# A change to a kernel

A Trainium2 kernel in Tile. Each change is traced through the code before it is run; then its result is given, and at the end why.

## The inputs

From the reference program:

~~~python
kernel_name = 'mk_adaln_d2_jaxref_r8_9ab8e8'
~~~

The reference program's inputs, by name, type and shape:

~~~text
L0_attn_x: float32 [2, 512, 512]
L0_attn_wq: float32 [512, 512]
L0_attn_wk: float32 [512, 128]
L0_attn_wv: float32 [512, 128]
L0_attn_wo: float32 [512, 512]
L0_ffn_A_w: float32 [512, 512]
L0_ffn_B_w: float32 [512, 512]
L0_ffn_Wq_w: float32 [16, 512]
L0_ffn_keys: float32 [64, 16]
L0_c: float32 [2, 512]
L0_wmod: float32 [512, 3072]
L1_attn_codes_attn: int32 [4, 512, 512]
L1_attn_scales_attn: float32 [4, 512, 8]
L1_attn_codes_gu: int32 [2, 1792, 512]
L1_attn_scales_gu: float32 [2, 1792, 8]
L1_attn_codes_down: int32 [512, 1792]
L1_attn_scales_down: float32 [512, 28]
L1_attn_lora_A_h: float32 [6, 16, 512]
L1_attn_lora_A_down: float32 [16, 1792]
L1_attn_lora_B_attn: float32 [4, 512, 16]
L1_attn_lora_B_gu: float32 [2, 1792, 16]
L1_attn_lora_B_down: float32 [512, 16]
L1_ffn_gate_q: int32 [1792, 512]
L1_ffn_gate_absmax: float32 [14336]
L1_ffn_up_q: int32 [1792, 512]
L1_ffn_up_absmax: float32 [14336]
L1_ffn_down_q: int32 [512, 1792]
L1_ffn_down_absmax: float32 [14336]
L1_c: float32 [2, 512]
L1_wmod: float32 [512, 3072]
~~~

## The kernel

This version passes the check below. Parts that the changes do not touch are left out, as marked.

~~~python
from contextlib import ExitStack
import numpy as np
import concourse.bass as bass
import concourse.tile as tile
from concourse import mybir
from concourse.masks import make_identity
from concourse._compat import with_exitstack
F32 = mybir.dt.float32
F32R = mybir.dt.float32r
BF16 = mybir.dt.bfloat16
I32 = mybir.dt.int32
AF = mybir.ActivationFunctionType
ALU = mybir.AluOpType
AX = mybir.AxisListType
PSUM = bass.MemoryType.PSUM
P = 128
D = 512
S = 512
KC = D // P
NB = 2
M = 1792
MC = M // P
NEG = -3.0e38
PAGES = {"a": 4, "b": 2, "c": 2, "e": 2}
NH = 7
NE = 4
NS = 4
LAG = 2
LEAD = 16
BEHIND = 2
FIRST = 4
NORM = (2, 5, 8, 12, 15, 17)
OUT0 = 62
THIRD = ((12, 14), (27, 29), (42, 44))
GU_V = False
AHEAD = 3
H_V = True
CHAINS = {
    "T": [
        ("T", 0.11966442316770554, -0.7024359107017517),
        ("A", 1.0, -0.35479098558425903),
        ("A", 1.0, -0.4242580533027649),
        ("A", 1.0, -0.23911428451538086),
        ("A", 1.0, -0.023302946239709854),
        ("U", 0.009608079679310322),
        ("A", 1.0, -0.09708293527364731),
        ("U", 0.02706592157483101),
        ("A", 1.0, -0.05876602977514267),
        ("U", 0.003400718793272972),
        ("A", 2.1011836528778076, -0.02460188791155815),
        ("K", 0.01657155342400074, 0.06300874799489975),
    ],
# ... lines 53 to 66 left out
FUNCS = {"S": AF.Sin, "T": AF.Tanh, "A": AF.Abs}
@with_exitstack
def adaln_kernel(ctx: ExitStack, tc: tile.TileContext, io: dict, out: bass.AP):
    nc = tc.nc
    cst = ctx.enter_context(tc.tile_pool(name="cst", bufs=1))
    xp = ctx.enter_context(tc.tile_pool(name="xp", bufs=1))
    wk = ctx.enter_context(tc.tile_pool(name="wk", bufs=2))
    hp = ctx.enter_context(tc.tile_pool(name="hp", bufs=1))
    w8 = ctx.enter_context(tc.tile_pool(name="w8", bufs=1))
    dqa = ctx.enter_context(tc.tile_pool(name="dqa", bufs=1))
    dr = ctx.enter_context(tc.tile_pool(name="dr", bufs=2, space=bass.MemoryType.DRAM))
    mid = ctx.enter_context(ExitStack())
    mg = mid.enter_context(tc.tile_pool(name="mg", bufs=1, side="right"))
    latt = ctx.enter_context(ExitStack())
    psp = [latt.enter_context(tc.tile_pool(name="ps", bufs=1, space=PSUM))]
    BANKS = {}
# ... lines 83 to 85 left out
    def pair_of(i, name):
        return psp[0].tile([P, 2, 512], F32, tag=f"pp{i}", name=name, bufs=1)
    def pair(name):
        i = next(i for i in turns if i in allowed)
        turns.remove(i)
        turns.append(i)
        return pair_of(i, name)
    def bank(name, tag="pp"):
        if len(psp) > 1:
            return psp[-1].tile([P, 512], F32, tag=f"s{tag}", name=name, bufs=BANKS[tag])
        if tag == "w":
            return psp[0].tile([P, 512], F32, tag="av", name=name, bufs=2)
        halves = spare if tag == "x" else half
        if not halves:
            p_ = pair_of(2, name) if tag == "x" else pair(name)
            halves.extend([p_[:, 1, :], p_[:, 0, :]])
        return halves.pop()
    apool = [None, "page_a", PAGES["a"]]
    def page(tag, name):
        if tag == "a":
            return apool[0].tile([P, D], F32, tag=apool[1], name=name, bufs=apool[2])
        return wk.tile([P, D], F32, tag=f"page_{tag}", name=name, bufs=PAGES[tag])
    def hpage(name):
        return hp.tile([P, S], F32R, tag="h", name=name, bufs=16)
    class Ring:
        def __init__(self, shape, dtype, tag, n, pool):
            self.shape, self.dtype, self.tag = shape, dtype, tag
            self.parts, self.at = [(pool, n)], 0
        def more(self, pool, n):
            self.parts.append((pool, n))
            self.at = 0
        def __call__(self, name):
            i = self.at % sum(n for _, n in self.parts)
            self.at += 1
            for j, (pool, n) in enumerate(self.parts):
                if i < n:
                    return pool.tile(self.shape, self.dtype, tag=f"{self.tag}{j}", name=name, bufs=n)
                i -= n
    wtile = Ring([P, KC, D], F32R, "w8", 4, w8)
    vtile = Ring([P, 1024], F32, "v", 2, dqa)
    ident = cst.tile([P, P], F32, name="ident")
    make_identity(nc, ident)
    idhalf = cst.tile([P, 2, P], BF16, name="idhalf")
    mask_h = cst.tile([P, 2, P], BF16, name="mask_h")
    nc.gpsimd.memset(idhalf, 0.0)
    nc.gpsimd.memset(mask_h, 0.0)
    for gg in range(2):
        for r in range(2):
            rows = slice(64 * gg, 64 * gg + 64)
            nc.gpsimd.affine_select(idhalf[rows, r, :], idhalf[rows, r, :], pattern=[[-1, P]], compare_op=ALU.not_equal, fill=1.0, base=64 * r, channel_multiplier=1)
            nc.gpsimd.affine_select(mask_h[rows, r, :], mask_h[rows, r, :], pattern=[[-1, P]], compare_op=ALU.is_ge, fill=NEG, base=64 * r, channel_multiplier=1)
    nhalf = cst.tile([P, 1], F32, name="nhalf")
    nc.gpsimd.memset(nhalf, -0.5)
    cbias = {n: cst.tile([P, len(c)], F32, name=f"cbias{n}") for n, c in CHAINS.items()}
    for n, c in CHAINS.items():
        for i, o in enumerate(c):
            if o[0] in FUNCS:
                nc.gpsimd.memset(cbias[n][:, i : i + 1], o[2])
    sel = cst.tile([P, 2], F32, name="sel")
    for b in range(2):
        nc.vector.tensor_reduce(sel[:, b : b + 1], ident.rearrange("p (j r) -> p r j", r=32)[:, b : b + 1, :], AX.X, ALU.add)
    identr = cst.tile([P, P], F32R, name="identr")
    nc.vector.tensor_copy(identr, ident)
    class Engine:
        def __init__(self, engine):
            self.engine, self.last, self.on = engine, None, False
        def __getattr__(self, name):
            def call(*args, **kw):
                m = getattr(self.engine, name)(*args, **kw)
                if self.on:
                    if self.last is not None:
                        tc.add_manual_dep(m.ins, self.last.name, mybir.DependencyInfo(mybir.DependencyClass.NoSync, mybir.DependencyReason.DATA), reason="order of attention's rounds")
                    self.last = m.ins
                return m
            return call
    act, vec, gp, sp = engines = [Engine(e) for e in (nc.scalar, nc.vector, nc.gpsimd, nc.sync)]
    def ordered(on):
        for e in engines:
            e.on, e.last = on, None
    def split(src, hi, lo, vector=False):
        if vector:
            vec.tensor_copy(hi, src)
        else:
            act.copy(hi, src)
        vec.tensor_tensor(lo, src, hi, ALU.subtract)
    def mm3(dst, ah, al, bh, bl, start=True, stop=True, matmul=nc.tensor.matmul):
        matmul(dst, ah, bh, start=start, stop=False)
        matmul(dst, ah, bl, start=False, stop=False)
        matmul(dst, al, bh, start=False, stop=stop)
    chain = [None]
    def pin(m):
        if chain[0] is not None:
            tc.add_manual_dep(m.ins, chain[0].name, mybir.DependencyInfo(mybir.DependencyClass.NoSync, mybir.DependencyReason.DATA), reason="order of the two passes and of what is made beside")
        chain[0] = m.ins
    def pinned(*args, **kw):
        pin(nc.tensor.matmul(*args, **kw))
    def pinned_transpose(*args):
        pin(nc.tensor.transpose(*args))
    def finish(gen):
        while True:
            try:
                next(gen)
            except StopIteration as e:
                return e.value
    def run(*gens):
        gens = list(gens)
        while gens:
            for g_ in list(gens):
                if next(g_, StopIteration) is StopIteration:
                    gens.remove(g_)
    def some(gen, n):
        for _ in range(n):
            if next(gen, StopIteration) is StopIteration:
                return
            yield
    sct = []
    def mods_start():
        for layer in range(2):
            ct = wk.tile([P, KC, 2], F32, name=f"ct{layer}", bufs=1)
            sp.dma_start(ct, io[f"L{layer}_c"])
            sct.append(ct)
    def mods_of(layer, pool):
        sc = pool.tile([P, KC, 32], F32, name=f"sc{layer}", bufs=1)
        gp.memset(sc, 0.0)
        gp.tensor_copy(sc[:, :, 0:2], sct[layer])
        sct[layer] = sc
    GROUPS = (((0, 2), (0, 3), (0, 4), (0, 5)), ((1, 0), (1, 1), (1, 2)), ((1, 3), (1, 4), (1, 5)))
    wmods, strips = {}, {}
    def mods_ss(wms):
        ss = cst.tile([P, 2, KC, 2], F32, name="ss0a")
# ... lines 216 to 226 left out
    def load_group(g):
        wmods[g] = []
        for k in range(KC):
            wm = wtile(f"wm{g}{k}").rearrange("p k n -> p (k n)")[:, 0 : D * len(GROUPS[g])].bitcast(F32)
            sp.dma_start(wm, io[f"wmod{g}"][k])
            wmods[g].append(wm)
            yield
    def group(g, ss_of):
        n = 32 * len(GROUPS[g])
        pm = bank(f"pm{g}", "x")
        for k in range(KC):
            for i, (layer, _) in enumerate(GROUPS[g]):
                pinned(pm[32 * i : 32 * i + 32, :], sct[layer][:, k, :], wmods[g][k][:, i * D : (i + 1) * D], start=(k == 0), stop=(k == KC - 1), tile_position=(0, 32 * i), skip_group_check=True)
        strip = mg.tile([P, D], F32, name=f"strip{g}")[0:n, :]
        act.activation(strip, pm[0:n, :], AF.Copy, scale=2.0)
        yield
        pf = bank(f"pf{g}", "x")
        for k in range(KC):
            pinned_transpose(pf[:, k * P : k * P + n], strip[:, k * P : (k + 1) * P], ident[0:n, 0:n])
        yield
        for i, ss, which in ss_of:
            vec.tensor_scalar(ss[:, which], pf.rearrange("p (k i r) -> p k i r", k=KC, i=4)[:, :, i, 0:2], 0.5, float(which), ALU.mult, ALU.add)
        mag = page("e", f"mag{g}")[0:n, :]
        vec.scalar_tensor_tensor(mag, strip, -1.0, strip, ALU.mult, ALU.max)
        yield
        vec.tensor_scalar(strip, strip, 0.0, 0.5, ALU.is_ge, ALU.subtract)
        yield
        vec.scalar_tensor_tensor(strip, mag, 0.5, strip, ALU.max, ALU.mult)
        strips[g] = strip
        yield
    grows = {}
    def gate_row(g):
        n = 32 * len(GROUPS[g])
        grows[g] = dr.tile([n, D], F32, name=f"grow{g}", bufs=1)
        sp.dma_start(grows[g], strips[g])
    def gate(g, i, at):
        gts = [xp.tile([P, D], F32, tag=f"gate{at}{b}", name=f"gate{g}{i}{b}") for b in range(NB)]
        for b in range(NB):
            sp.dma_start(gts[b], grows[g][32 * i + b : 32 * i + b + 1, :].to_broadcast([P, D]))
        return gts
    def layernorm_T(b, ss, tag, transpose=nc.tensor.transpose, bk="pp", keep=None):
        st = wk.tile([P, 4, 6], F32, tag="st", name=f"st{tag}{b}")
        mv = wk.tile([P, 4, 2], F32, tag="mv", name=f"mv{tag}{b}")
# ... lines 270 to 272 left out
        rs = wk.tile([P, 4], F32, tag="rs", name=f"rs{tag}{b}")
# ... lines 274 to 292 left out
    nres = [0]
    def residual(t, pd, gate):
        nres[0] += 1
        tmp = page("e", f"rt{nres[0]}")
        vec.tensor_tensor(tmp, pd, gate, ALU.mult)
        gp.tensor_tensor(xt[t], xt[t], tmp, ALU.add)
# ... lines 299 to 313 left out
    def load_codes(codes_ap, name):
        c_t = ctile(f"c{name}")
        sp.dma_start(c_t, codes_ap)
        return c_t
    def dequant(codes_ap, scales_ap, name, chain):
        c_t = load_codes(codes_ap, name)
        s_t = stile(f"s{name}")
        for r in range(2):
            sp.dma_start(s_t[64 * r : 64 * r + 64, :], scales_ap[r : r + 1, :].to_broadcast([64, 1024]))
        v = yield from table(c_t, name, chain)
        vec.scalar_tensor_tensor(v, v, -1.0, s_t, ALU.max, ALU.mult)
        return v
    def load_w(name, n, dst=None, stage=None):
        src = io[name].rearrange("(k p) n -> p k n", p=P)
        wh, wl = dst or (wtile(f"wh_{name}"), wtile(f"wl_{name}"))
        if n == D:
            for i in range(2):
                f = stage(f"w_{name}{i}") if stage else vtile(f"w_{name}{i}").rearrange("p (a n) -> p a n", a=2)
                sp.dma_start(f, src[:, 2 * i : 2 * i + 2, :])
                for j in range(2):
                    split(f[:, j, :], wh[:, 2 * i + j, :], wl[:, 2 * i + j, :])
        else:
            f = page("c", f"w_{name}")[:, 0 : KC * n].rearrange("p (k n) -> p k n", k=KC)
            sp.dma_start(f, src)
            split(f, wh, wl)
        return wh, wl
    def merged(pool, late, matmul):
        wsum = pool.tile([P, 2 * D], F32, name="wsum")
        sn = pool.tile([P, 2, 3, 16], F32, name="sn")
        sp.dma_start(sn, io["scales_qkv"])
        vec.tensor_scalar_mul(sn, sn, 1.0 / 3.0)
        def lora(name, n, a, b):
            ab = pool.tile([P, 2, D], F32, tag="lab", name=f"lab{name}", bufs=1)
            at, bt = ab[0:n, 0, :], ab[0:n, 1, :]
            sp.dma_start(at, a)
            sp.dma_start(bt, b)
            return at, bt
        def lora_a(hf):
            la, lb = lora(f"a{hf}", 48, io["A_qkv"], io["B_qkvT"])
            vec.tensor_scalar_mul(lb, lb, 1.0 / 3.0)
            return la, lb
        def early_units():
            units = [("a", j) for j in range(3)] + [("o", hf) for hf in range(2)]
            for n, (kind, j) in enumerate(units):
# ... lines 358 to 361 left out
                if n + 1 < len(units):
                    k_, j_ = units[n + 1]
                    sp.dma_start(codes, io["codes_qkv"][j_, 0] if k_ == "a" else io["codes_o"][j_])
                if kind == "a":
                    scaled(v, 0, j)
                    yield
                    if j:
                        vec.tensor_tensor(wsum, wsum, v, ALU.add)
                        yield
                else:
                    s_t = early_v()
                    for r in range(2):
                        sp.dma_start(s_t[64 * r : 64 * r + 64, :], io["scales_o"][j][r : r + 1, :].to_broadcast([64, 1024]))
                    yield
                    yield
                    vec.scalar_tensor_tensor(v, v, -1.0, s_t, ALU.max, ALU.mult)
                    vos.append(v)
                    yield
                yield "unit"
        def scaled(v, hf, j):
            v3 = v.rearrange("p (c w) -> p c w", c=16)
            vec.scalar_tensor_tensor(v3, v3, -1.0, sn[:, hf, j, :].unsqueeze(2).to_broadcast([P, 16, 64]), ALU.max, ALU.mult)
        def late_unit(j):
            c_t = stile(f"c{j}1").bitcast(I32) if j == 1 else ctile(f"c{j}1")
            sp.dma_start(c_t, io["codes_qkv"][j, 1])
            v = yield from table(c_t, f"a{j}1", "T", None if j else wsum)
            scaled(v, 1, j)
            yield
            if j:
                vec.tensor_tensor(wsum, wsum, v, ALU.add)
                yield
        def late_units():
            gens, rest = [late_unit(0), late_unit(1)], [late_unit(2)]
            while gens:
                for g_ in list(gens):
                    if next(g_, StopIteration) is StopIteration:
                        gens.remove(g_)
                        gens += rest
                        rest = []
                yield
        def half_a(hf, la, lb, tag):
            wah, wal = [late().tile([P, KC, 256], F32R, tag=f"wa{o}", name=f"wa{o}{hf}", bufs=1) for o in range(2)]
            for mm in range(2):
                pl = bank(f"pl{hf}{mm}", tag)
                for i in range(2):
                    mcc = 2 * mm + i
                    matmul(pl[:, 256 * i : 256 * i + 256], lb[:, mcc * P : (mcc + 1) * P], la[:, 256 * hf : 256 * hf + 256], start=True, stop=True)
                vv = wsum[:, mm * D : (mm + 1) * D]
                vec.tensor_tensor(vv, vv, pl, ALU.add)
            split(wsum.rearrange("p (m i) -> p m i", m=4), wah, wal)
            yield
            return wah, wal
        def product(hf, wah, wal):
            for ii in range(2):
                i = 2 * hf + ii
                pm_ = bank(f"pmt{i}", "B")
                for m in range(KC):
                    mm3(pm_, wah[:, m, ii * P : (ii + 1) * P], wal[:, m, ii * P : (ii + 1) * P], woh[:, m, :], wol[:, m, :], m == 0, m == KC - 1, matmul)
                    if m == 0:
                        matmul(pm_[:, i * P : (i + 1) * P], identr, identr, start=False, stop=False, skip_group_check=True)
                split(pm_, mt[0][:, i, :], mt[1][:, i, :])
                yield
        vos = []
        la, lb = lora_a(0)
        yield from early_units()
        a0 = yield from half_a(0, la, lb, "B")
        a3, b3 = lora("o", 16, io["A_o"], io["B_oT"])
        woh, wol = wtile("woh"), wtile("wol")
        for hf, v in enumerate(vos):
            for mm in range(2):
                mcc = 2 * hf + mm
# ... lines 433 to 438 left out
        la, lb = lora_a(1)
        yield from product(0, *a0)
        yield from late_units()
        a1 = yield from half_a(1, la, lb, "B")
        yield from product(1, *a1)
    mt = []
    l0p = latt.enter_context(tc.tile_pool(name="l0p", bufs=1, side="right"))
    ap_ = latt.enter_context(tc.tile_pool(name="at", bufs=2, side="right"))
    apool[0] = l0p
    def etile(name):
        return ap_.tile([P, 2, 512], F32, tag="E", name=name, bufs=NE)
    def qtile(i):
        return ap_.tile([P, 4, S], F32R, tag=f"QS{i}", name=f"QS{i}", bufs=1)
    mods_start()
    xt = []
    def load_x(b):
        for t in range(4 * b, 4 * b + 4):
            x_t = xp.tile([P, D], F32, name=f"x{t}")
            sp.dma_start(x_t, io["x"][t * P : (t + 1) * P, :])
            xt.append(x_t)
    load_x(0)
    wms0 = []
    for n in range(2):
        wms0.append([])
        for i in range(2):
            wm = etile(f"wm0_{n}{i}")
            sp.dma_start(wm, io["wmod_a"].rearrange("(k p) n -> p k n", p=P)[:, 2 * i : 2 * i + 2, n * D : (n + 1) * D])
            wms0[-1] += [wm[:, 0, :], wm[:, 1, :]]
    for ct in sct:
        act.activation(ct, ct, AF.Silu)
    for layer in range(2):
        mods_of(layer, mg)
    kv = wtile("kv").rearrange("p k (i n) -> p i k n", i=4)
    wkv = vtile("wkv").rearrange("p (a k c) -> p a k c", a=2, k=KC)
    for i, name in enumerate(("wk", "wv")):
        sp.dma_start(wkv[:, i], io[name].rearrange("(k p) n -> p k n", p=P))
        split(wkv[:, i], kv[:, 2 * i], kv[:, 2 * i + 1])
    wkk, wvv = (kv[:, 0], kv[:, 1]), (kv[:, 2], kv[:, 3])
    wq = load_w("wq", D, stage=etile)
    load_x(1)
    KSs, QSs = [], []
    for i in range(NS):
        KS = l0p.tile([P, S], F32R, name=f"KS{i}")
        gp.memset(KS.bitcast(F32), 1.0)
        KSs.append(KS)
        QSs.append(qtile(i))
    Vs, kds, qds = [], [], {}
    for b in range(NB):
        V = l0p.tile([P, 4, 8, 16, 2], F32, name=f"V{b}")
        gp.memset(V, 1.0)
        Vs.append(V)
    def inputs_of(b, matmul, transpose, bk):
        hh, hl = yield from layernorm_T(b, ssa, "a", transpose, bk)
        if b:
            bk = "x"
        def project(w, c, name):
            pq = bank(f"p{name}", bk)
            for k in range(KC):
                mm3(pq, w[0][:, k, c * P : (c + 1) * P], w[1][:, k, c * P : (c + 1) * P], hh[k], hl[k], k == 0, k == KC - 1, matmul)
                yield
            return pq
        def stacked(pq, name, scale, order):
            f = page("c", f"f{name}")
            act.activation(f, pq, AF.Copy, scale=scale)
            hl_ = hpage(f"h{name}"), hpage(f"l{name}")
            act.copy(hl_[0], f)
            yield
            vec.tensor_tensor(hl_[1], f, hl_[0], ALU.subtract)
            d = dr.tile([P, 3, S], F32, name=f"d{name}", bufs=1)
            for i, o in enumerate(order):
                sp.dma_start(d[:, i, :], hl_[o].bitcast(F32))
            return d
        kds.append((yield from stacked((yield from project(wkk, 0, f"k{b}")), f"k{b}", 1.0, (0, 1, 0))))
        qds[b, 0] = yield from stacked((yield from project(wq, 0, f"q{b}0")), f"q{b}0", 0.25, (0, 0, 1))
        if b == 0:
            load_step(0)
        pv = yield from project(wvv, 0, f"v{b}")
        vf = page("c", f"vf{b}")
        act.copy(vf, pv)
        for c in range(1, KC):
            qds[b, c] = yield from stacked((yield from project(wq, c, f"q{b}{c}")), f"q{b}{c}", 0.25, (0, 0, 1))
            if b == 0:
                load_step(c)
            if c == 1:
                pvt = bank(f"pvt{b}", bk)
                for t in range(4):
                    transpose(pvt[:, t * P : (t + 1) * P], vf[:, t * P : (t + 1) * P], ident)
                yield
                V = Vs[b]
                vec.tensor_copy(V[:, :, :, :, 0], pvt.rearrange("p (t g d) -> p t g d", t=4, g=8))
    steps = [(b, c) for b in range(NB) for c in range(KC)]
    def load_step(s, halves=(0, 1)):
        b, c = steps[s]
        for gg in halves:
            q = qds[b, c].rearrange("(h g d) s t -> g (d s) h t", g=2, d=16)[gg]
            gp.dma_start(QSs[s % NS][64 * gg : 64 * gg + 48, :, :], q)
            gp.dma_start(KSs[s % NS][64 * gg : 64 * gg + 48, :], kds[b][32 * c + 16 * gg : 32 * c + 16 * gg + 16].rearrange("d s t -> (d s) t"))
    def pass1():
        todo = []
        def turn(s, mx):
            pmx = pair(f"pmx{s}")[:, 0, :]
            pinned_transpose(pmx[0:32, 0:P], mx.rearrange("p g h t -> p (g h t)"), ident)
            mr = ap_.tile([32, P], F32R, tag="mr", name=f"mr{s}", bufs=1)
            act.activation(mr, pmx[0:32, 0:P], AF.Copy, scale=-1.0)
            for g in range(2):
                gp.dma_start(QSs[s % NS][64 * g + 48 : 64 * g + 49, :, :], mr[16 * g : 16 * g + 16, :])
        for s in range(8):
            KS, QS = KSs[s % NS], QSs[s % NS]
            mx = ap_.tile([P, 2, 4, 4], F32, tag="mx", name=f"mx{s}")
            for t in range(4):
                nk = (t + 1) * P
                per = 512 // nk
                for h0 in range(0, 4, per):
                    p1 = pair(f"p1{s}{t}{h0}")
                    pv1 = p1[:, :, 0 : per * nk].rearrange("p g (j n) -> p g j n", j=per)
                    for r in range(2):
                        for gg in range(2):
                            rows = slice(64 * gg, 64 * gg + 64)
                            pinned(pv1[:, gg, :, nk - P : nk], idhalf[rows, r, :], mask_h[rows, r, :].unsqueeze(1).to_broadcast([64, per, P]), start=(r == 0), stop=False, skip_group_check=True)
                    for j in range(per):
                        for gg in range(2):
                            rows = slice(64 * gg, 64 * gg + 48)
                            pinned(pv1[:, gg, j, :], QS[rows, h0 + j, t * P : (t + 1) * P], KS[rows, 0:nk], start=False, stop=(j == per - 1), skip_group_check=True)
                    vec.tensor_reduce(mx[:, :, h0 : h0 + per, t], pv1, AX.X, ALU.max)
                    if todo:
                        todo[0][0] -= 1
                        if not todo[0][0]:
                            turn(*todo.pop(0)[1:])
                    if (t, h0 + per) == (3, 4):
                        todo.append([BEHIND, s, mx])
                    yield
        for o in todo:
            turn(*o[1:])
            yield
    os_ = {}
    ready = []
    due = {}
    def at(n, f):
        due.setdefault(n, []).append(f)
    def pass2():
        for s in range(8):
            b, c = steps[s]
            KS, QS = KSs[s % NS], QSs[s % NS]
            num = page("a", f"num{s}")
            dd = dr.tile([8, S], F32, tag="dd", name=f"dd{s}")
            for qb in range(4):
                if qb % 2 == 0:
                    pav = psp[0].tile([P, 2, 2, P], F32, tag="av", name=f"pav{s}{qb}", bufs=2)
                for kb in range(qb + 1):
                    p2 = pair(f"p2{s}{qb}{kb}")
                    for gg in range(2):
                        rows = slice(64 * gg, 64 * gg + 49)
                        pinned(p2[:, gg, :].rearrange("p (j n) -> p j n", j=4), KS[rows, kb * P : (kb + 1) * P], QS[rows, :, qb * P : (qb + 1) * P], start=True, stop=True)
                    E = etile(f"E{s}{qb}{kb}")
                    act.activation(E, p2, AF.Exp)
                    if kb == qb:
                        dg = E.rearrange("p g (j n) -> p (g j) n", j=4)
                        gp.affine_select(dg, dg, pattern=[[0, 8], [1, P]], compare_op=ALU.is_ge, fill=0.0, base=0, channel_multiplier=-1)
                    def values(n, E=E, s=s, qb=qb, kb=kb, pav=pav, num=num, dd=dd):
                        b, c = steps[s]
                        for gg in range(2):
                            for j in range(4):
                                first_of = kb == 0 and qb % 2 == 0 and gg == 0
                                pinned(pav[32 * j : 32 * j + 32, gg, qb % 2, :], Vs[b][:, kb, 2 * c + gg].rearrange("p d x -> p (d x)"), E[:, gg, j * P : (j + 1) * P], start=first_of, stop=(kb == qb), tile_position=(0, 32 * j), skip_group_check=True)
                        if kb == qb and qb % 2:
                            q0 = (qb - 1) * P
                            av = page("b", f"av{s}{qb}").rearrange("p (g n) -> p g n", g=2)
                            act.copy(av, pav.rearrange("p g a n -> p g (a n)"))
                            sp.dma_start(dd.rearrange("(g j) t -> j g t", g=2)[:, :, q0 : q0 + 2 * P], av.rearrange("(j r) g t -> r j g t", r=32)[1])
                            for gg in range(2):
                                sp.dma_start(num[64 * gg : 64 * gg + 64, q0 : q0 + 2 * P], av.rearrange("(p x) g t -> x p g t", x=2)[0][:, gg, :])
                        if (kb, qb) == (3, 3):
                            norms[s] = norm(s, num, dd)
                            if s < 7:
                                for i in NORM:
                                    at(n + i, lambda: next(norms[s], None))
                    ready.append(values)
                    yield
    norms = {}
    def norm(s, num, dd):
        b, c = steps[s]
        rec = page("a", f"rec{s}")
        cd = ap_.tile([P, 32], F32, tag="cd", name=f"cd{s}", bufs=1)
        sp.dma_start(cd, dd.rearrange("h (a n) -> (h a) n", n=32))
        yield
        vec.reciprocal(cd, cd)
        rd = dr.tile([8, S], F32, tag="rd", name=f"rd{s}")
        sp.dma_start(rd.rearrange("h (a n) -> (h a) n", n=32), cd)
        yield
        sp.dma_start(rec, rd.unsqueeze(1).to_broadcast([8, 16, S]))
        yield
        gp.tensor_tensor(num, num, rec, ALU.mult)
        yield
        oh, ol = os_[b, c] = hpage(f"oh{s}"), hpage(f"ol{s}")
        act.copy(oh, num)
        yield
        vec.tensor_tensor(ol, num, oh, ALU.subtract)
    def out_proj(b, t, pw, k):
        oh, ol = os_[b, k]
        ts = slice(t * P, (t + 1) * P)
        mm3(pw, oh[:, ts], ol[:, ts], wo[0][:, k, :], wo[1][:, k, :], k == 0, k == KC - 1, pinned)
    def load_beside(name, wh, wl, f, cast):
        sp.dma_start(f, io[name].rearrange("(k p) n -> p k n", p=P))
        yield
        for k in range(KC):
            cast(wh[:, k, :], f[:, k, :])
            yield
            vec.tensor_tensor(wl[:, k, :], f[:, k, :], wh[:, k, :], ALU.subtract)
            yield
    def beside():
        def load(g, n):
            gen = load_group(g)
            for i in n:
                at(i, lambda: next(gen, None))
        def make(g, ss_of, n):
            gen = group(g, ss_of)
            for i in n:
                at(i, lambda: next(gen, None))
        load(0, (-8, 0, 2, 4))
        make(0, ((1, ssb, 0), (2, ssb, 1)), (12, 13, 14, 15, 16))
        load(1, (13, 15, 17, 19))
        at(19, lambda: gate_row(0))
        at(24, lambda: ga0.extend(gate(0, 0, 0)))
        at(26, lambda: gb0.extend(gate(0, 3, 1)))
        make(1, ((0, ss1a, 0), (1, ss1a, 1)), (27, 28, 29, 30, 31))
        at(34, lambda: gate_row(1))
        load(2, (28, 30, 32, 34))
        make(2, ((0, ss1b, 0), (1, ss1b, 1)), (42, 43, 44, 45, 46))
        at(49, lambda: gate_row(2))
        for name, to, n, q, cast, when in (("wo", wo, 50, 0, act.copy, (53, 54, 55, 57, 58, 60, 61, 62)), ("A_wT", wa, 60, 1, vec.tensor_copy, range(64, 72))):
            def begin(name=name, to=to, q=q, cast=cast, when=when):
                to.extend([wtile(f"wh_{name}"), wtile(f"wl_{name}")])
                gen = load_beside(name, *to, qtile(q).bitcast(F32), cast)
                next(gen)
                for i in when:
                    at(i, lambda: next(gen, None))
            at(n, begin)
        pws = {}
        for t in range(4):
            n0 = OUT0 + 4 * t + t // 2
            for k in range(KC):
                def piece(t=t, k=k):
                    if k == 0:
                        pws[t] = bank(f"pw0{t}", "x")
                    out_proj(0, t, pws[t], k)
                at(n0 + k, piece)
            at(n0 + KC, lambda t=t: residual(t, pws[t], ga0[0]))
    wo, wa, ga0, gb0 = [], [], [], []
    ssb, ss1a, ss1b = [cst.tile([P, 2, KC, 2], F32, name=f"ss{n}") for n in ("0f", "1a", "1f")]
    ssa = mods_ss(wms0)
    finish(inputs_of(0, pinned, pinned_transpose, "pp"))
    codes = ap_.tile([P, 1024], I32, name="codes", bufs=1)
    def early_v():
        return ap_.tile([P, 1024], F32, tag="early_v", name="early_v", bufs=1)
    merge = merged(mg, lambda: hkp, pinned)
    while next(merge) != "unit":
        pass
    second = inputs_of(1, pinned, pinned_transpose, "pp")
    for _ in range(5):
        next(second)
    half.clear()
    units = [1]
    def unit_part():
        if units[0] < 5 and next(merge) == "unit":
            units[0] += 1
    for n in range(-LEAD, 80):
        if n < 0 or n >= OUT0 or n % 10 in (0, 2, 3, 5, 7, 9):
            at(n, unit_part)
    beside()
    wr = mg.tile([P, KC, 32], F32, name="wr")
    keysT = mg.tile([P, 64], F32, name="keysT")
    def router_weights():
        sp.dma_start(wr, io["Wq_wT"].rearrange("(k p) n -> p k n", p=P))
        sp.dma_start(keysT, io["keysT"])
    at(55, router_weights)
    first, scores = pass1(), pass2()
    ordered(True)
    for n in range(-LEAD, 80):
        allowed[:] = [0, 1] if n < 0 or n >= OUT0 or any(a <= n <= b_ for a, b_ in THIRD) else [0, 1, 2]
        next(first, None)
        if n >= 0 and n % 10 == 0:
            next(first, None)
        if n >= 0:
            next(scores)
        if n % 10 in (0, 2) and 10 <= n <= 42:
            load_step(n // 10 + 3, (n % 10 // 2,))
        if n < 0:
            for _ in range(2):
                next(second, None)
        if n == -1:
            finish(second)
            spare.clear()
        for f in due.pop(n, ()):
            f()
        if len(ready) > LAG:
            ready.pop(0)(n)
    for n in range(80, 80 + LAG):
        for f in due.pop(n, ()):
            f()
        ready.pop(0)(n)
    for n in sorted(due):
        for f in due.pop(n):
            f()
    ordered(False)
# ... lines 743 to 745 left out
    latt.close()
    lps = ctx.enter_context(ExitStack())
    psp.append(lps.enter_context(tc.tile_pool(name="ps1", bufs=1, space=PSUM, reuse_waits="tile")))
    BANKS.update(A=4, B=4)
    mtpool = mid.enter_context(tc.tile_pool(name="mt", bufs=1, side="right", reuse_waits="tile"))
    mt += [mtpool.tile([P, KC, D], F32R, name=n) for n in ("mth", "mtl")]
    hkp = mid.enter_context(tc.tile_pool(name="hkeep", bufs=1, side="right", reuse_waits="tile"))
    apool[0] = hkp
    dqc = ctx.enter_context(tc.tile_pool(name="dqc", bufs=1, reuse_waits="tile"))
    ctile = Ring([P, 1024], I32, "codes", 1, dqc)
    stile = Ring([P, 1024], F32, "scl", 1, dqc)
    lff = mid.enter_context(ExitStack())
    fp = lff.enter_context(tc.tile_pool(name="ff", bufs=1, side="right", reuse_waits="tile"))
    lns, hks, gates, zgs, zs = {}, {}, {}, {}, {}
    def norm_f(b):
        hks[b] = []
        def keep(name):
            hks[b].append(fp.tile([P, D], F32, tag="hk", name=name, bufs=3) if hks[b] else page("b", name))
            return hks[b][-1]
        lns[b] = yield from layernorm_T(b, ssb, "f", pinned_transpose, "B", keep)
    def router(b):
        hh, hl = lns[b]
# ... lines 768 to 770 left out
        qr = page("c", f"qr{b}")
        act.copy(qr, pr)
        psr = bank(f"psr{b}", "B")
        for t in range(4):
            pinned(psr[:, 64 * t : 64 * t + 64], qr[:, t * P : (t + 1) * P], keysT, start=True, stop=True)
        sc_ = fp.tile([P, 4, 64], F32, tag="rsc", name=f"rsc{b}")
        act.copy(sc_, psr[:, 0:256].rearrange("p (t e) -> p t e", t=4))
        s2 = fp.tile([P, 4, 64], F32, tag="rs2", name=f"rs2{b}")
        s3 = fp.tile([P, 4, 64], F32, tag="rs3", name=f"rs3{b}")
        m8 = fp.tile([P, 4, 2, 8], F32, tag="m8", name=f"m8{b}")
        nm = fp.tile([P, 4], F32, tag="nm", name=f"nm{b}")
# ... lines 782 to 788 left out
        for t in range(4):
            act.activation(ex[:, t, :], sc_[:, t, :], AF.Exp, bias=nm[:, t : t + 1])
        vec.tensor_tensor(s3, s3, sc_, ALU.not_equal)
        vec.tensor_tensor(ex, ex, s3, ALU.mult)
        sm = fp.tile([P, 4], F32, tag="sm", name=f"sm{b}")
# ... lines 794 to 799 left out
    def inner(b, t, tag="A"):
        hh, hl = lns[b]
        pz = bank(f"pz{b}{t}", tag)
        for k in range(KC):
            mm3(pz, hh[k][:, t * P : (t + 1) * P], hl[k][:, t * P : (t + 1) * P], wa[0][:, k, :], wa[1][:, k, :], k == 0, k == KC - 1, pinned)
        zg = fp.tile([P, D], F32, tag="zg", name=f"zg{b}{t}", bufs=2)
        vec.tensor_tensor(zg.rearrange("p (e r) -> p e r", r=8), pz.rearrange("p (e r) -> p e r", r=8), gates[b][:, t, :].unsqueeze(2).to_broadcast([P, 64, 8]), ALU.mult)
        zgs[b, t] = zg
    def turned(b, t):
        pt = bank(f"pzt{b}{t}", "B")
        for k in range(KC):
            pinned_transpose(pt[:, k * P : (k + 1) * P], zgs[b, t][:, k * P : (k + 1) * P], ident)
        zh, zl = [fp.tile([P, KC, P], F32R, tag=f"z{i}", name=f"z{i}{b}{t}", bufs=2) for i in range(2)]
        split(pt.rearrange("p (k n) -> p k n", k=KC), zh, zl)
        zs[b, t] = zh, zl
    def outer(b, t):
        zh, zl = zs[b, t]
        pb = bank(f"pb{b}{t}", "B")
        for k in range(KC):
            mm3(pb, zh[:, k, :], zl[:, k, :], wb[0][:, k, :], wb[1][:, k, :], k == 0, k == KC - 1, pinned)
        residual(4 * b + t, pb, gb0[b])
    wb = load_w("B_wT", D, dst=[fp.tile([P, KC, D], F32R, name=f"wb{i}") for i in range(2)])
    pw1 = [bank(f"pw1{t}", "A") for t in range(4)]
    def out_tiles(ks):
        for t in range(4):
            for k in ks:
                out_proj(1, t, pw1[t], k)
            if ks[-1] == KC - 1:
                residual(4 + t, pw1[t], ga0[1])
    def step(n):
        for _ in range(n):
            next(merge, None)
# ... lines 832 to 860 left out
    def norm_c(b):
        lns[b] = yield from layernorm_T(b, ss1a, "c", pinned_transpose, "B")
    ga1 = gate(1, 2, 0)
    for t in range(4):
        outer(1, t)
# ... lines 866 to 871 left out
    def merged_of(b):
        hh, hl = lns[b]
        pos = []
        for i in range(KC):
            po = bank(f"po{b}{i}", "A")
            for k in range(KC):
                mm3(po, mt[0][:, k, i * P : (i + 1) * P], mt[1][:, k, i * P : (i + 1) * P], hh[k], hl[k], k == 0, k == KC - 1, pinned)
            pos.append(po)
        for k in range(KC):
            split(pos[k], hh[k], hl[k])
    def rows_of(b):
        hh, hl = lns[b]
        for t in range(4):
            px = bank(f"px{b}{t}", "B")
            for k in range(KC):
                for j, hx in enumerate((hh, hl)):
                    pinned(px[:, k * P : (k + 1) * P], hx[k][:, t * P : (t + 1) * P], identr, start=(j == 0), stop=(j == 1), skip_group_check=True)
            residual(4 * b + t, px, ga1[b])
    def inner_lora(b):
        hh, hl = lns[b]
        pu = bank(f"pu{b}", "B")
        for k in range(KC):
            mm3(pu[0:96, :], agu[0][:, k, :], agu[1][:, k, :], hh[k], hl[k], k == 0, k == KC - 1, pinned)
        u3 = lp.tile([96, S], F32R, name=f"u3{b}")
        act.copy(u3, pu[0:96, :])
        vec.tensor_tensor(u3[32:64, :], pu[32:64, :], u3[32:64, :], ALU.subtract)
        xs.append((hh, hl, u3))
    def stacked3(src, rows, n, low, pool, name):
        r = pool.tile([rows, n], F32R, name=name)
        lo = slice(32 * low, 32 * low + rows - 64)
        for o in range(0, n, D):
            f = page("c", f"f{name}{o}")[0:rows, 0 : min(D, n - o)]
            rr = r[:, o : min(n, o + D)]
            sp.dma_start(f, src[:, o : min(n, o + D)])
            act.copy(rr, f)
            vec.tensor_tensor(rr[lo, :], f[lo, :], rr[lo, :], ALU.subtract)
        return r
    PARTS = ((0, 4), (4, 8), (8, 12), (12, MC))
    order = []
    for tag in "af":
        for j0, j1 in PARTS:
            order += [(tag, "g", j) for j in range(j0, j1)] + [(tag, "d", jj) for jj in range(j0 // 2, j1 // 2)]
    made, parts = {}, {}
    def make(u):
        tag, kind, j = u
        name = f"{kind}{tag}{j}"
        v = finish(dequant(io[f"codes_{tag}{kind}"][j], io[f"scales_{tag}{kind}"][j], name, "T" if len(parts) <= FIRST else "S"))
        if tag == "a" and kind == "d":
            yield
            for i2 in range(2):
                pl = bank(f"pl{name}{i2}", "w")
                nc.tensor.matmul(pl, lora["ad"][:, (2 * j + i2) * P : (2 * j + i2 + 1) * P], lora["bd"], start=True, stop=True)
                vv = v[:, 512 * i2 : 512 * i2 + 512]
                vec.tensor_tensor(vv, vv, pl, ALU.add)
        w = wtile(f"w{name}").rearrange("p k n -> p (k n)")
        wh, wl = w[:, 0:1024], w[:, 1024:2048]
        split(v, wh, wl, GU_V)
        made[u] = wh, wl
    def weights(u, ahead=None):
        n = order.index(u)
        for i in range(len(parts), min(n + (AHEAD if ahead is None else ahead) + 1, len(order))):
            parts[i] = make(order[i])
            next(parts[i], None)
        for i in range(n + 3):
            if i in parts:
                next(parts[i], None)
        return made[u]
    lp = ctx.enter_context(tc.tile_pool(name="lp", bufs=1, reuse_waits="tile"))
    lora = {"bgu": stacked3(io["B_gu3"], 96, 2 * M, 2, lp, "bgu")}
    agu = [hkp.tile([P, KC, 96], F32R, name=f"agu{i}") for i in range(2)]
    load_w("A_gu3T", 96, agu)
    merged_of(0)
    finish(norm_c(1))
    rows_of(0)
    inner_lora(0)
    gb1 = gate(2, 2, 1)
    merged_of(1)
    rows_of(1)
    inner_lora(1)
    lps.close()
    psp[-1] = ctx.enter_context(tc.tile_pool(name="ps2", bufs=1, space=PSUM, reuse_waits="tile"))
    BANKS.update(pp=6, w=2)
    weights(order[0])
    def gated(tag, xs, gate_of, hm):
        hs = {}
        def up(j, b):
            wh, wl = weights((tag, "g", j))
            pgu = []
            for g in range(2):
                pg = bank(f"pgu{tag}{j}{b}{g}")
                for k in range(KC):
                    o = k * 256 + g * P
                    mm3(pg, wh[:, o : o + P], wl[:, o : o + P], xs[b][0][k], xs[b][1][k], k == 0, k == KC - 1 and tag == "f")
                if tag == "a":
                    nc.tensor.matmul(pg, lora["bgu"][:, 256 * j + g * P : 256 * j + g * P + P], xs[b][2], start=False, stop=True)
                pgu.append(pg)
            sg = page("b", f"sg{tag}{j}{b}")
            act.activation(sg, pgu[0], AF.Silu)
            vec.tensor_tensor(sg, sg, pgu[1], ALU.mult)
            hh = hm.tile([P, S], F32R, tag="hmh", name=f"hmh{tag}{j}{b}", bufs=NH)
            hl = hm.tile([P, S], F32R, tag="hml", name=f"hml{tag}{j}{b}", bufs=NH)
            split(sg, hh, hl, H_V)
            hs[j, b] = hh, hl
        def down(j0, j1, b, done=None):
            wd = {}
            for jj in range(j0 // 2, j1 // 2):
                w = weights((tag, "d", jj))
                for i in range(2):
                    wd[2 * jj + i] = w[0][:, i * D : (i + 1) * D], w[1][:, i * D : (i + 1) * D]
            for t in range(4):
                pd = bank(f"pd{tag}{j0}{b}{t}")
                for j in range(j0, j1):
                    mm3(pd, hs[j, b][0][:, t * P : (t + 1) * P], hs[j, b][1][:, t * P : (t + 1) * P], wd[j][0], wd[j][1], j == j0, j == j1 - 1)
                residual(4 * b + t, pd, gate_of[b])
                if done:
                    done(4 * b + t)
        return up, down
    mid.close()
    w8b = ctx.enter_context(tc.tile_pool(name="w8b", bufs=1, reuse_waits="tile"))
    wtile.more(w8b, 2)
    dqb = ctx.enter_context(tc.tile_pool(name="dqb", bufs=1, reuse_waits="tile"))
    vtile.more(dqb, 1)
    ctile.more(dqb, 1)
    stile.more(dqb, 1)
    lp2 = ctx.enter_context(tc.tile_pool(name="lp2", bufs=1, reuse_waits="tile"))
    lora["ad"] = stacked3(io["A_down3"], 80, M, 1, lp2, "ad")
    lora["bd"] = stacked3(io["B_down3"], 80, D, 2, lp2, "bd")
    hm = ctx.enter_context(tc.tile_pool(name="hm", bufs=1, side="right", reuse_waits="tile"))
    apool[:] = hm, "hmh", NH
    def store(t):
        sp.dma_start(out[t * P : (t + 1) * P, :], xt[t])
    up, down = gated("a", xs, ga1, hm)
    for j0, j1 in PARTS[:-1]:
        for j in range(j0, j1):
            up(j, 0)
            up(j, 1)
        down(j0, j1, 0)
        down(j0, j1, 1)
    norm_d = [layernorm_T(b, ss1b, "d") for b in range(NB)]
    xs = [None, None]
    j0, j1 = PARTS[-1]
    for b in range(NB):
# ... lines 1014 to 1025 left out
    for j0, j1 in PARTS:
        for j in range(max(j0, 2), j1):
            up(j, 0)
            up(j, 1)
        down(j0, j1, 0, store if j1 == MC else None)
        down(j0, j1, 1, store if j1 == MC else None)
def lay_out(inputs):
    g = {k: np.asarray(v) for k, v in inputs.items()}
# ... lines 1034 to 1041 left out
    a["wmod2"] = w1[:, 3 * D :].reshape(KC, P, 3 * D)
    for n in ("wq", "wk", "wv", "wo"):
        a[n] = g[f"L0_attn_{n}"]
    a["wq"] = a["wq"].reshape(D, KC, 2, 4, 16).transpose(0, 1, 3, 2, 4).reshape(D, D)
    a["A_wT"] = g["L0_ffn_A_w"].T
    a["B_wT"] = g["L0_ffn_B_w"].T
    a["Wq_wT"] = np.pad(g["L0_ffn_Wq_w"].T, ((0, 0), (0, 16)))
# ... lines 1049 to 1064 left out
    def three(m):
        r = np.zeros((80, m.shape[1]), np.float32)
        for i in range(3):
            r[32 * i : 32 * i + 16] = m
        return r
    a["A_down3"] = three(g["L1_attn_lora_A_down"])
    a["B_down3"] = three(g["L1_attn_lora_B_down"].T)
    def gu(codes, scales):
        c = codes.reshape(2, MC, P, KC, P).transpose(1, 4, 3, 0, 2).reshape(MC, P, 2 * KC * P)
        s = scales.reshape(2, MC, P, KC, 2).transpose(1, 4, 3, 0, 2).reshape(MC, 2, 2 * KC * P)
        return c, s
    def down(codes, scales):
        c = codes.T.reshape(MC // 2, 2, P, D).transpose(0, 2, 1, 3).reshape(MC // 2, P, 2 * D)
        s = scales.T.reshape(MC // 2, 2, 2, D).transpose(0, 2, 1, 3).reshape(MC // 2, 2, 2 * D)
        return c, s
# ... lines 1080 to 1087 left out
def kernel(**inputs):
    import concourse.bacc as _bacc
    from concourse.bass_utils import run_bass_kernel_spmd as _run
    nc = _bacc.Bacc("TRN2", target_bir_lowering=False, num_devices=1)
    arrays, io = {}, {}
    for name, a in lay_out(inputs).items():
        arrays[f"in_{name}"] = a
        io[name] = nc.dram_tensor(f"in_{name}", a.shape, mybir.dt.from_np(a.dtype), kind="ExternalInput").ap()
    out = nc.dram_tensor("out_0", (NB * S, D), F32, kind="ExternalOutput").ap()
# ... lines 1097 to 1101 left out
~~~

## The check

Each version is built for the chip and then run in the instruction-level simulator with its race detector on. The run must end, and the outputs must be finite and agree with the reference within bounds. A version can fail by a data race, a semaphore race, a deadlock, NaN or inf, wrong values, a read of memory that it has not written, or a refusal by the build. The simulator fills memory that was never written with NaN and refuses most reads of bytes that still belong to an earlier tile. Tile gives a tile its slot at its first write; tiles of one tag take their slots in the order in which the code first writes them, while other ready work may be reordered; a deadlock over slots is found when the kernel is built. The race detector takes semaphore waits and drains, with what follows from them, as order. Queue order serves between TensorE's matmuls and transposes, except in the row-tile case below; on another engine it does not order a compute instruction's write after an earlier compute instruction's read, whatever the distance. It also counts as data races, when nothing orders them, two engines on one PSUM bank and 32-partition quadrant, reads included; two matmuls from different row tiles of one tiling mode into one bank and quadrant; and two Pool instructions in which different Q7 cores both read or both write the same 16 partitions, the cores being counted from each operand's start partition. A wait on an engine's compute instruction covers its earlier compute instructions. Most reads of SBUF or PSUM bytes last written under another tensor's name are refused, padding included.

## Change 1, to the kernel above

~~~diff
--- before.py
+++ after.py
@@ -29,8 +29,9 @@
 LEAD = 16
 BEHIND = 2
 FIRST = 4
-NORM = (2, 5, 8, 12, 15, 17)
+NORM = (2, 7, 10, 14, 16, 18)
 OUT0 = 62
+FIRST_UNIT = -13
 THIRD = ((12, 14), (27, 29), (42, 44))
 GU_V = False
 AHEAD = 3
@@ -497,26 +498,23 @@
                 mm3(pq, w[0][:, k, c * P : (c + 1) * P], w[1][:, k, c * P : (c + 1) * P], hh[k], hl[k], k == 0, k == KC - 1, matmul)
                 yield
             return pq
-        def stacked(pq, name, scale, order):
+        def parts(pq, name, scale):
             f = page("c", f"f{name}")
             act.activation(f, pq, AF.Copy, scale=scale)
             hl_ = hpage(f"h{name}"), hpage(f"l{name}")
             act.copy(hl_[0], f)
             yield
             vec.tensor_tensor(hl_[1], f, hl_[0], ALU.subtract)
-            d = dr.tile([P, 3, S], F32, name=f"d{name}", bufs=1)
-            for i, o in enumerate(order):
-                sp.dma_start(d[:, i, :], hl_[o].bitcast(F32))
-            return d
-        kds.append((yield from stacked((yield from project(wkk, 0, f"k{b}")), f"k{b}", 1.0, (0, 1, 0))))
-        qds[b, 0] = yield from stacked((yield from project(wq, 0, f"q{b}0")), f"q{b}0", 0.25, (0, 0, 1))
+            return hl_
+        kds.append((yield from parts((yield from project(wkk, 0, f"k{b}")), f"k{b}", 1.0)))
+        qds[b, 0] = yield from parts((yield from project(wq, 0, f"q{b}0")), f"q{b}0", 0.25)
         if b == 0:
             load_step(0)
         pv = yield from project(wvv, 0, f"v{b}")
         vf = page("c", f"vf{b}")
         act.copy(vf, pv)
         for c in range(1, KC):
-            qds[b, c] = yield from stacked((yield from project(wq, c, f"q{b}{c}")), f"q{b}{c}", 0.25, (0, 0, 1))
+            qds[b, c] = yield from parts((yield from project(wq, c, f"q{b}{c}")), f"q{b}{c}", 0.25)
             if b == 0:
                 load_step(c)
             if c == 1:
@@ -530,9 +528,13 @@
     def load_step(s, halves=(0, 1)):
         b, c = steps[s]
         for gg in halves:
-            q = qds[b, c].rearrange("(h g d) s t -> g (d s) h t", g=2, d=16)[gg]
-            gp.dma_start(QSs[s % NS][64 * gg : 64 * gg + 48, :, :], q)
-            gp.dma_start(KSs[s % NS][64 * gg : 64 * gg + 48, :], kds[b][32 * c + 16 * gg : 32 * c + 16 * gg + 16].rearrange("d s t -> (d s) t"))
+            rows = slice(64 * gg, 64 * gg + 48)
+            for i in range(3):
+                gp.dma_start(QSs[s % NS][rows].rearrange("(i d) h t -> i d h t", d=16)[i], qds[b, c][i // 2].rearrange("(h g d) t -> g d h t", g=2, d=16)[gg])
+            K3 = KSs[s % NS][rows].rearrange("(i d) t -> i d t", d=16)
+            kh, kl = [k_[32 * c + 16 * gg : 32 * c + 16 * gg + 16, :] for k_ in kds[b]]
+            gp.dma_start(K3[0::2], kh.unsqueeze(0).to_broadcast([2, 16, S]))
+            gp.dma_start(K3[1], kl)
     def pass1():
         todo = []
         def turn(s, mx):
@@ -655,17 +657,17 @@
             for i in n:
                 at(i, lambda: next(gen, None))
         load(0, (-8, 0, 2, 4))
-        make(0, ((1, ssb, 0), (2, ssb, 1)), (12, 13, 14, 15, 16))
+        make(0, ((1, ssb, 0), (2, ssb, 1)), (12, 13, 15, 17, 20))
         load(1, (13, 15, 17, 19))
-        at(19, lambda: gate_row(0))
-        at(24, lambda: ga0.extend(gate(0, 0, 0)))
-        at(26, lambda: gb0.extend(gate(0, 3, 1)))
-        make(1, ((0, ss1a, 0), (1, ss1a, 1)), (27, 28, 29, 30, 31))
-        at(34, lambda: gate_row(1))
+        at(23, lambda: gate_row(0))
+        at(27, lambda: ga0.extend(gate(0, 0, 0)))
+        at(30, lambda: gb0.extend(gate(0, 3, 1)))
+        make(1, ((0, ss1a, 0), (1, ss1a, 1)), (27, 28, 30, 32, 35))
+        at(38, lambda: gate_row(1))
         load(2, (28, 30, 32, 34))
-        make(2, ((0, ss1b, 0), (1, ss1b, 1)), (42, 43, 44, 45, 46))
-        at(49, lambda: gate_row(2))
-        for name, to, n, q, cast, when in (("wo", wo, 50, 0, act.copy, (53, 54, 55, 57, 58, 60, 61, 62)), ("A_wT", wa, 60, 1, vec.tensor_copy, range(64, 72))):
+        make(2, ((0, ss1b, 0), (1, ss1b, 1)), (42, 43, 45, 47, 50))
+        at(53, lambda: gate_row(2))
+        for name, to, n, q, cast, when in (("wo", wo, 50, 0, act.copy, (56, 57, 58, 59, 60, 61, 62, 63)), ("A_wT", wa, 60, 1, vec.tensor_copy, range(64, 72))):
             def begin(name=name, to=to, q=q, cast=cast, when=when):
                 to.extend([wtile(f"wh_{name}"), wtile(f"wl_{name}")])
                 gen = load_beside(name, *to, qtile(q).bitcast(F32), cast)
@@ -702,7 +704,7 @@
         if units[0] < 5 and next(merge) == "unit":
             units[0] += 1
     for n in range(-LEAD, 80):
-        if n < 0 or n >= OUT0 or n % 10 in (0, 2, 3, 5, 7, 9):
+        if n >= OUT0 or (n >= 0 and n % 10 in (0, 2, 3, 5, 8, 9)) or FIRST_UNIT <= n < 0:
             at(n, unit_part)
     beside()
     wr = mg.tile([P, KC, 32], F32, name="wr")
@@ -937,6 +939,10 @@
                 next(parts[i], None)
         return made[u]
     lp = ctx.enter_context(tc.tile_pool(name="lp", bufs=1, reuse_waits="tile"))
+    dqb = ctx.enter_context(tc.tile_pool(name="dqb", bufs=1, reuse_waits="tile"))
+    vtile.more(dqb, 1)
+    ctile.more(dqb, 1)
+    stile.more(dqb, 1)
     lora = {"bgu": stacked3(io["B_gu3"], 96, 2 * M, 2, lp, "bgu")}
     agu = [hkp.tile([P, KC, 96], F32R, name=f"agu{i}") for i in range(2)]
     load_w("A_gu3T", 96, agu)
@@ -989,10 +995,6 @@
     mid.close()
     w8b = ctx.enter_context(tc.tile_pool(name="w8b", bufs=1, reuse_waits="tile"))
     wtile.more(w8b, 2)
-    dqb = ctx.enter_context(tc.tile_pool(name="dqb", bufs=1, reuse_waits="tile"))
-    vtile.more(dqb, 1)
-    ctile.more(dqb, 1)
-    stile.more(dqb, 1)
     lp2 = ctx.enter_context(tc.tile_pool(name="lp2", bufs=1, reuse_waits="tile"))
     lora["ad"] = stacked3(io["A_down3"], 80, M, 1, lp2, "ad")
     lora["bd"] = stacked3(io["B_down3"], 80, D, 2, lp2, "bd")
~~~

### Trace

1. The hunks, in order.
 - Constants: `NORM` is stretched and `FIRST_UNIT = -13` is new.
 - `stacked` becomes `parts`. The DRAM tiles `d{name}` disappear, and `kds`/`qds` now hold pairs of `[P, S]` F32R SBUF tiles of tag `h` (16 slots).
 - `load_step` becomes three Q copies and two K copies per half, SBUF to SBUF, on `gp`.
 - `beside`: later rounds for `make`, `gate_row`, `gate` and the `wo` casts.
 - `unit_part`: other rounds.
 - `dqb` (one v, one codes, one scl slot, 4 KiB each) opens before `stacked3`, while `mid` is still open.

2. `NORM`. The values of (3,3) for step s are popped at n = 10s+11. The generator's parts then run at 10s+13, 18, 21, 25, 27 and 29. Are four `page_a` slots enough? `num{s}` is first written about 10s+4 and last read at 10s+29. `rec{s}` is written at 10s+21 and last read at 10s+25. At n=24, num0, num1, rec0 and num2 are live, which is four. At n=31, num0 and rec0 are gone. At n=34, num1, num2, rec1 and num3 are live, four again. `cd` (one slot) is used from 10s+13 to 10s+18, and the next one starts at 10s+23. The slots suffice.

3. `os_[0,3]`: its `ol` is made at 41+18 = 59, and `out_proj(0,0)` with k=3 runs at 65. The order holds.

4. Slots of tag `h`. The layer norm's hh and hl take 8 pages, k takes 2 and the four q take 8, so 18 against 16. Can the 17th page wait for ever? It belongs to the fourth q. Its `act.copy(hl_[0], f)` follows the projection's last matmul, and those matmuls are the last printed readers of the 8 layer-norm pages. For b=0 the q and k pages are also released by the `load_step` copies, traced at each c. For b=1, 10 pages stay live after n=-1, because steps 4 to 7 load at 10/12, 20/22, 30/32 and 40/42. `oh0` at n=27 finds k1, q12 and q13 live (6 pages), and `oh1` at 37 finds 4 plus os 2. Later, os alone grows to at most 16 for all eight steps. No slot cycle appears.

5. Who writes the bytes that `load_step` reads? `act.copy(hl_[0], f)` and `vec.tensor_tensor(hl_[1], f, hl_[0], ALU.subtract)`, under the same tile names, before the pair is returned. For b=1 `finish(second)` is at n=-1 and the first read at n=10. Dependencies between these engines and the DMA are Tile's. The writer check is satisfied.

6. Row meaning. Old rows were (d s) and new rows are (i d). Q holds hi, hi, lo (`i // 2` = 0, 0, 1). K holds hi in `K3[0::2]` and lo in `K3[1]`. The products are hh, hl, lh, as before. Row 48 keeps the 1.0 memset in KS and `mr` in QS. The Pool queue may cast, so F32R to F32R is legal there. The intended arithmetic is right.

7. Addresses of the Q source. `qds[b, c][i // 2].rearrange("(h g d) t -> g d h t", g=2, d=16)[gg]` has partition 32h + 16gg + d. For gg=0 the pattern is d: 16 partitions at step 1; h: 4 at step 32 partitions; t: 512. Can an SBUF operand of a DMA carry that? The Trainium skill's DMA page says that an SBUF-side pattern whose non-leading dim steps whole partitions builds and runs but mis-addresses, since the partition comes from dim 0 only and later steps are applied inside that partition's row. For h=0, partition d is right. For h=1 the step is 32 rows of 2048 bytes, so the read begins 65,536 bytes beyond the page's start in the same partition. The page is 2048 bytes, and all of tag `h` spans only 32 KiB. For h=3 the distance is 196,608 bytes. The read lands in other tiles or beyond them.

8. Does any line close it? The old source was `dr.tile([P, 3, S])`, DRAM, where a flat step is legal, and its SBUF side `QSs[...][64*gg : 64*gg+48, :, :]` had a single partition dim. The retained `av.rearrange("(j r) g t -> r j g t", r=32)[1]` steps 32 partitions, but as its leading dim, then g and t in the row. The `mr` copy also has one partition dim. Those forms meet the rule, and the new Q source does not.

9. Addresses of the K copies. `K3[0::2]` has i: 2 at step 32 partitions, then d: 16 at step 1 partition, then t. Here d is non-leading and steps one row of 2048 bytes, so under the same rule d=1 writes 2048 bytes on in partition 64gg instead of the next partition. `K3[1]` and `kl` have one partition dim each and are fine. `kh.unsqueeze(0).to_broadcast([2, 16, S])` has a leading step of 0 and then partitions in dim 1, the same form. Both sides fall under the page's warning. The exemption it names, a destination walked through a shape register, is not visible here.

10. `beside`. Group 0: matmuls at 12, transposes 13, mag 15, strip 17 and 20, `gate_row` 23, gates 27 and 30. Group 1: 27, 28, 30, 32, 35, row 38. Group 2: 42, 43, 45, 47, 50, row 53. `load(1)` starts at 13, after the matmuls of 12. The `wo` casts for k=0 are at 56/57 and for k=3 at 62/63, against reads at 62 and 65. The order closes.

11. `unit_part`. There are 13 calls before 0 instead of 16, and six per ten rounds as before. The bodies of `table` and the lines after the loop are left out, so whether 68 calls finish four units is not decided here.

12. `dqb` adds 12 KiB while `mid` is open. `hkp`, the closing of `lff` and other users are partly left out, so the total cannot be formed. The Ring's `at` resets to 0 and its three parts rotate, and Tile's waits guard each slot.

13. Weighing. Schedules, slots and the contraction's meaning hold. The fault met first is in `load_step(0)`, on every schedule: the Q source leaves its page for h=1 to 3. Whether the simulator applies the partition rule or reads the pattern flat is the remaining doubt; read flat, the change is correct. The forecast is a read of bytes that belong to other tiles or to none.

Verdict before the run: it reads memory that it has not written, or goes out of bounds (chance of passing: 45 in 100).

### Result

The version deadlocked.

~~~text
DeadlockException: Deadlock detected!
Tile labo_3327 (needed by I-3328, InstDMACopy from kernel.py::155) is waiting for a slot of tag 'lab' of pool 'mg' (bufs=1); all of that tag's slots are held by laba0_470.
Tile p1300_1256 (needed by I-1257, InstMatmult from kernel.py::182) is waiting for a slot of tag 'pp2' of pool 'ps' (bufs=1); all of that tag's slots are held by pm0_1170.
If the tiles on a line above must be live at the same time, raise bufs= for their tag or give some of them another tag.
  line 1099, in kernel: with tile.TileContext(nc) as tc:
~~~

## Trying a fix

`p1300_1256` waits for `pp2`, held by `pm0_1170`. Bank `pm0` takes a half of pair 2 at n=12, `pf0` the other half at 13; the last reader of `pf0` is the third part's `vec.tensor_scalar`. Change 1 moved that part from 14 to 15, but `THIRD` keeps pair 2 from the passes only for 12 to 14. Pass 1 has 11 pieces per step, so p1300 is piece 33, traced at n=15, before `due`. Under `ordered(True)` its `tensor_reduce` precedes that reader: a cycle. `labo_3327` waits for `laba0_470`, whose pinned matmuls follow. Reads at 30 and 45 repeat the slip. A repair can cover the read's round; widening `THIRD` keeps the new rounds of `make`.

~~~diff
--- before.py
+++ after.py
@@ -33,5 +33,5 @@
 OUT0 = 62
 FIRST_UNIT = -13
-THIRD = ((12, 14), (27, 29), (42, 44))
+THIRD = ((12, 15), (27, 30), (42, 45))
 GU_V = False
 AHEAD = 3
~~~

With pair 2 withheld through 15, 30 and 45, each `pf` is read in program order before a pass can take its pair, so the cycle goes for all three groups. Pairs 0 and 1 already serve alone elsewhere. What the deadlock may have hidden remains: the partition steps inside the `load_step` copies, and the count of `unit_part` calls. The copies are the largest doubt; a pass is somewhat likelier than not. Chance of passing: 62 in 100.

The patched version was refused by the build.

~~~text
AssertionError: AP partition dimension must have nonzero step
  line 1099, in kernel: with tile.TileContext(nc) as tc:
~~~

### A second try, on top of the first

The slot deadlock no longer shows; the build now refuses an access pattern that the first fault hid. The message names no DMA, but `kh.unsqueeze(0).to_broadcast([2, 16, S])` fits it: `kh` is an SBUF slice, and the new dim 0 is the broadcast of 2 with step 0, while the 16 partitions move to dim 1. The change's source was introduced with the SBUF pages; a DRAM source may repeat so. `K3[0::2]` and the Q source, with h stepping 32 partitions behind d, are the same slip: the Trainium skill's DMA page takes the partition from dim 0 only. With SBUF on both sides, a repair needs one partition dim on both sides of every copy. Slices of 16 partitions, per third and per head for Q, give that and keep the SBUF path.

~~~diff
--- before.py
+++ after.py
@@ -529,11 +529,11 @@
         b, c = steps[s]
         for gg in halves:
-            rows = slice(64 * gg, 64 * gg + 48)
             for i in range(3):
-                gp.dma_start(QSs[s % NS][rows].rearrange("(i d) h t -> i d h t", d=16)[i], qds[b, c][i // 2].rearrange("(h g d) t -> g d h t", g=2, d=16)[gg])
-            K3 = KSs[s % NS][rows].rearrange("(i d) t -> i d t", d=16)
-            kh, kl = [k_[32 * c + 16 * gg : 32 * c + 16 * gg + 16, :] for k_ in kds[b]]
-            gp.dma_start(K3[0::2], kh.unsqueeze(0).to_broadcast([2, 16, S]))
-            gp.dma_start(K3[1], kl)
+                rows = slice(64 * gg + 16 * i, 64 * gg + 16 * i + 16)
+                for h in range(4):
+                    o = 32 * h + 16 * gg
+                    gp.dma_start(QSs[s % NS][rows, h, :], qds[b, c][i // 2][o : o + 16, :])
+                o = 32 * c + 16 * gg
+                gp.dma_start(KSs[s % NS][rows, :], kds[b][i % 2][o : o + 16, :])
     def pass1():
         todo = []
~~~

Each copy now has 16 partitions in dim 0 at step 1 and one contiguous run of 512, on both sides. Row 16i + d of a half gets hi, hi, lo for Q and hi, lo, hi for K, so the three products stand. A half issues 15 copies instead of 5, all ordered by Tile. The `unit_part` count rests on left-out lines and remains the risk; a pass is likelier than not. Chance of passing: 72 in 100.

The patched version passed the check.

The pass confirms both patches together: the deadlock is gone and the build accepts the copies. The change's rounds and its SBUF path stay. The repair gives up pair 2 for the passes at 15, 30 and 45, and issues 15 copies per half for 5. By the same argument, moving only the third parts of `make` back to 14, 29 and 44 would remove the slot cycle too; that was not run. Whether the Q source or `K3[0::2]` alone would fail was not run, and the patched version was not run on a chip. The second try calls these two "the same slip" as the broadcast, but of the new patterns only that of `kh` has step 0 in dim 0, which is what the message reports; the other two step partitions in a later dim, which is a separate rule.

## Why change 1 failed

A slot is free only after its last reader, and `Engine`'s `add_manual_dep` keeps the vector queue in traced order, so a reader traced behind the new tile's reduce can never free it. Before the change, 14, 29 and 44 lay inside `THIRD`.

The second rule is the build's: dim 0 of an SBUF pattern is its partitions and may not have step 0. Before, `stacked` wrote the repeated rows to DRAM.

On a chip. The build stops while the instructions are being ordered, so no program exists and nothing reaches a chip.

The trace in hindsight. Step 10 went wrong: it ended with "The order closes" without setting 15, 30 and 45 against the ranges of `THIRD`, and did not name the `pf` read that shares the `mag` part. The line `allowed[:] = ...`, the call order in the loop and the `Engine` chain were all printed. Step 4 sought a slot cycle only in tag `h`, so "Schedules, slots and the contraction's meaning hold" in step 13 was false.

Step 9 did see the "leading step of 0", but counted it as "the same form" as the other partition steps, not as a pattern that the build could refuse. So step 13 was also wrong that "read flat, the change is correct", and wrong to call the Q source the fault met first. Neither failing build reached the simulator. The patched version replaces the patterns of steps 7 and 9, so its pass does not settle how the Q source or `K3[0::2]` would have been read. Step 12 miscounted, without effect on the result: in the printed lines no ring has three parts; `vtile` has two, with three slots, and `ctile` and `stile` have two, with two slots.

To carry over. When a change moves parts of a generator to other rounds, compare the last read of each tile with the rounds in which its slot is kept from other users, and check what a manual order on the reader's engine puts before that read. When either side of a DMA comes to lie in SBUF, check that dim 0 of its pattern steps real partitions and that no later dim does, a destination walked through a shape register excepted.
